# A change to a kernel

A Trainium2 kernel in raw Bass. Each change is traced through the code before it is run; then its result is given, and at the end why.

## The inputs

From the reference program:

~~~python
kernel_name = 'mk_prb_d1_jaxref_r4_dbcecd'
_drawn_inputs = setup_inputs
def setup_inputs(seed: int=0):
    np.random.seed(seed)
    _w = jnp.asarray
    def _L0_attn_setup():
        import jax, jax.numpy as jnp
        import numpy as np
        B, L, D_IN, D_OUT, H, WIN = (1, 512, 256, 256, 16, 64)
        D_H = D_OUT // H
        key = jax.random.key(seed)
        ks = jax.random.split(key, 5)
        s = 0.02
        return {'x': jax.random.normal(ks[0], (B, L, D_IN), dtype=jnp.float32), 'Wq': jax.random.normal(ks[1], (D_IN, D_OUT), dtype=jnp.float32) * s, 'Wk': jax.random.normal(ks[2], (D_IN, D_OUT), dtype=jnp.float32) * s, 'Wv': jax.random.normal(ks[3], (D_IN, D_OUT), dtype=jnp.float32) * s, 'Wo': jax.random.normal(ks[4], (D_OUT, D_IN), dtype=jnp.float32) * s}
    _L0_attn_in = _L0_attn_setup()
    def _L0_ffn_setup():
        import jax, jax.numpy as jnp
        import numpy as np
        EPS = 1e-06
        LN_EPS = 1e-05
        def _absmean_core(W):
            gamma = jnp.mean(jnp.abs(W)) + EPS
            Ws = W / gamma
            Wq = jnp.sign(Ws) * jnp.minimum(jnp.round(jnp.abs(Ws)), 1.0)
            return (Wq, gamma)
        @jax.custom_vjp
        def absmean(W):
            return _absmean_core(W)[0]
        def _absmean_fwd(W):
            Wq, gamma = _absmean_core(W)
            return (Wq, gamma)
        def _absmean_bwd(gamma, g):
            return (g / gamma,)
        absmean.defvjp(_absmean_fwd, _absmean_bwd)
        def layernorm(x, w, b, eps=LN_EPS):
            mu = jnp.mean(x, axis=-1, keepdims=True)
            var = jnp.mean((x - mu) ** 2, axis=-1, keepdims=True)
            return (x - mu) * jax.lax.rsqrt(var + eps) * w + b
        key = jax.random.key(seed)
        k1, k2, k3 = jax.random.split(key, 3)
        d, h = (256, 1024)
        B, T = (8, 512)
        return {'x': jax.random.normal(k1, (B, T, d), jnp.float32), 'W_fc': jax.random.normal(k2, (h, d), jnp.float32), 'ln_w': jnp.ones((h,), jnp.float32), 'ln_b': jnp.zeros((h,), jnp.float32), 'W_proj': jax.random.normal(k3, (d, h), jnp.float32)}
    _L0_ffn_in = _L0_ffn_setup()
    _d = {'L0_attn_x': _L0_attn_in['x'], 'L0_attn_Wq': _L0_attn_in['Wq'], 'L0_attn_Wk': _L0_attn_in['Wk'], 'L0_attn_Wv': _L0_attn_in['Wv'], 'L0_attn_Wo': _L0_attn_in['Wo'], 'L0_ffn_W_fc': _L0_ffn_in['W_fc'], 'L0_ffn_ln_w': _L0_ffn_in['ln_w'], 'L0_ffn_ln_b': _L0_ffn_in['ln_b'], 'L0_ffn_W_proj': _L0_ffn_in['W_proj']}
    _x0 = _d['L0_attn_x']
    _d['L0_attn_x'] = jax.random.normal(jax.random.fold_in(jax.random.key(seed), 1), (8, 512, 256), dtype=_x0.dtype)
    del _x0
    return _d
def setup_inputs(seed=0):
    import zlib
    import numpy as np
    out = dict(_drawn_inputs(seed))
    spreads = {'L0_ffn_ln_w': (1.0, 0.2), 'L0_ffn_ln_b': (0.0, 0.1)}
    factors = {'L0_attn_Wq': 8.0, 'L0_attn_Wk': 8.0, 'L0_attn_Wv': 8.0, 'L0_attn_Wo': 8.0}
    for name, (base, spread) in spreads.items():
        noise = np.random.default_rng([zlib.crc32(name.encode()), seed]).standard_normal(out[name].shape)
        drawn = base * np.exp(spread * noise) if base else spread * noise
        out[name] = jnp.asarray(drawn.astype(out[name].dtype))
    for name, factor in factors.items():
        out[name] = (out[name] * factor).astype(out[name].dtype)
    return out
~~~

## The kernel

This version passes the check below. Parts that the changes do not touch are left out, as marked.

~~~python
import concourse.bass as bass
from concourse import mybir
from contextlib import ExitStack
def attention_and_ternary_ffn(
    nc: bass.Bass,
    x: bass.AP,
    w_q: bass.AP,
    w_k: bass.AP,
    w_v: bass.AP,
    w_o: bass.AP,
    w_fc: bass.AP,
    ln_w: bass.AP,
# ... lines 13 to 15 left out
):
# ... lines 17 to 23 left out
    P = 128
    NB, L, D = x.shape
    HID = w_fc.shape[1]
    H = 16
    DH = D // H
    W = 64
    NT = L // P
    KD = D // P
    NH = HID // P
    NF = NH // 2
    NJ = L // W
    NP = H // 2
    HALF = NJ // 2
    VC = 2 * DH + 1
# ... lines 38 to 42 left out
    with ctx:
        def sb(name, shape, dt):
            return ctx.enter_context(nc.sbuf_tensor(name, shape, dt))
# ... lines 46 to 50 left out
        fc_t = sb("fc_t", [P, KD, HID], fp16)
# ... lines 52 to 54 left out
        lnw_s = sb("lnw_s", [P, NH], fp32)
# ... lines 56 to 66 left out
        ident = sb("ident", [P, P], fp32)
        ones = sb("ones", [P, P], fp32)
# ... lines 69 to 71 left out
        mask_k = sb("mask_k", [P, 2, P], bf16)
        bn6 = sb("bn6", [P, NT, 6], fp32)
        mv = sb("mv", [P, NT, 2], fp32)
        veps = sb("veps", [P, NT], fp32)
        rstd = sb("rstd", [P, NT], fp32)
        xn = sb("xn", [P, NT, D], fp32)
        res = sb("res", [P, NT, D], fp32)
        xt_hi = sb("xt_hi", [P, KD, L], fp16)
        xt_lo = sb("xt_lo", [P, KD, L], fp16)
        qk_split = sb("qk_split", [P, 2, KD, 2, L], fp16)
        q_stack = sb("q_stack", [P, NP, NJ, P], fp16)
# ... lines 83 to 98 stand in the diff
        p_parts = sb("p_parts", [P, 2, PB, NP, P], fp16)
        p_hi, p_lo = p_parts[:, 0], p_parts[:, 1]
        flat = p_parts[:].rearrange("p a s u n -> p (a s u n)")
        proj_t32 = flat[:, 0:2 * NH * D].bitcast(fp32).rearrange("p (k n) -> p k n", k=NH)
        below = flat[:, 2 * NH * D:3 * NH * D]
        w_raw = probs[:].rearrange("p s u n -> p (s u n)")[:, 0:4 * KD * D].rearrange("p (a k n) -> p a k n", a=4, k=KD)
        rden = sb("rden", [P, NJ, NP], fp32)
# ... lines 106 to 113 stand in the diff
        nrm2 = sb("nrm2", [P, NT], fp32)
        y_bufs = sb("y_bufs", [P, 3, NT, D], fp32)
        y_tmp, y_ffn, y_out = y_bufs[:, 0], y_bufs[:, 1], y_bufs[:, 2]
        proj_raw = y_bufs[:, 0:2].rearrange("p a t n -> p (a t) n")
        scratch = nc.dram_tensor("qk_scratch", [2, 2, D, L], fp16, kind="Internal").ap()
        big = [ctx.enter_context(nc.psum_tensor(f"big{i}", [P, 2, 512], fp32)) for i in range(3)]
        small = [ctx.enter_context(nc.psum_tensor(f"small{i}", [P, 512], fp32)) for i in range(2)]
        PER = {}
        def event(name, per, unit=1, ahead=0):
            PER[name] = (sem(name), per * unit, unit, per * unit if ahead else 0)
            return name
        x_loaded = event("x_loaded", 1, 16)
# ... lines 126 to 132 stand in the diff
        v_done = event("v_done", 1)
# ... lines 134 to 140 stand in the diff
        ct_done = event("ct_done", 2)
        wo_done = event("wo_done", NT)
        xt_hi_ready = event("xt_hi_ready", 1)
        qk_hi_ready = event("qk_hi_ready", 2)
        v_hi_ready = event("v_hi_ready", 1)
        gelu_ready = event("gelu_ready", NF)
        square_ready = event("square_ready", NF)
        exp_ready = event("exp_ready", NJ)
        p_hi_ready = event("p_hi_ready", NJ, ahead=1)
        ct_hi_ready = event("ct_hi_ready", 2)
        xn_ready = event("xn_ready", 1)
        veps_ready = event("veps_ready", 1)
        xt_ready = event("xt_ready", 1)
        qk_ready = event("qk_ready", 2)
        v_ready = event("v_ready", 1)
        g_hi_ready = event("g_hi_ready", NH)
# ... lines 157 to 164 stand in the diff
        rden_ready = event("rden_ready", NJ)
        ctx_ready = event("ctx_ready", NJ, ahead=1)
        ct_ready = event("ct_ready", 2, ahead=1)
# ... lines 168 to 182 stand in the diff
        pool_const = sem("pool_const")
        consts_ready = sem("consts_ready")
        dve_pre = sem("dve_pre")
# ... lines 186 to 199 left out
        def count(b, name, n):
            _, per, unit, start = PER[name]
            return b * per + (n * unit + start)
        def wait(eng, b, name, n):
            eng.wait_ge(PER[name][0], count(b, name, n))
        def sig(name):
            return PER[name][0], PER[name][2]
# ... lines 207 to 223 stand in the diff
                slot[j] = ring[i % len(ring)]
        def wait_slot(eng, b, order, i):
            mine = slot[order[i]]
# ... lines 227 to 241 stand in the diff
            def load_x(b):
                sp.dma_start(x_in[:], x[b].rearrange("(t p) d -> p t d", p=P)).then_inc(*sig(x_loaded))
            def write_scratch(b, s):
                for part, ready in enumerate((qk_hi_ready, qk_ready)):
                    wait(sp, b, ready, s + 1)
                    sp.dma_start(scratch[s, part].rearrange("(k p) n -> p k n", p=P),
                                 qk_split[:, s, :, part]).then_inc(*sig(scratch_written[s]))
            def load_stack(b, s):
                wait(sp, b, scratch_written[s], 2)
                for half in range(2):
                    for a in range(2):
                        for c in range(2):
                            r = half * 4 * DH + (a * 2 + c) * DH
                            src = scratch[s, a if s == 0 else c].rearrange("(u d i) n -> u d i n", u=2, d=DH)[half]
                            if s == 0:
                                src = src.rearrange("d i (j q) -> d (i j) q", q=W)
                                dst = q_stack[r:r + DH].rearrange("p i j (u q) -> p (i j) u q", u=2)[:, :, half]
                            else:
                                dst = k_stack[r:r + DH, :, W:]
                            sp.dma_start(dst, src).then_inc(*sig(stacks_loaded))
            def shift_values(b):
                for part, ready in enumerate((v_hi_ready, v_ready)):
                    wait(sp, b, ready, 1)
                    sp.dma_start(v_odd[0:W, part, 1:NT], v_even[W:P, part, 0:NT - 1]).then_inc(*sig(v_shifted))
# ... lines 266 to 272 stand in the diff
                wait(sp, b, y_ready, t + 1)
                sp.dma_start(out[b, t * P:(t + 1) * P, :], y_out[:, t]).then_inc(*sig(stored))
            load_x(0)
# ... lines 276 to 279 left out
            sp.dma_start(fc_raw, w_fc.rearrange("(k p) n -> p k n", p=P)).then_inc(fc_loaded, 16)
# ... lines 281 to 292 left out
            with sp.Fori(0, NB - 1) as b:
# ... lines 294 to 305 left out
                wait(sp, b, st_done, NJ)
# ... lines 307 to 316 left out
            last = NB - 1
# ... lines 318 to 321 left out
            wait(sp, last, stored, NT)
        @block.gpsimd
        def _(pool):
# ... lines 325 to 330 left out
            def token_rstd(b):
                wait(pool, b, veps_ready, 1)
                g.tensor_tensor(rstd[:], veps[:], expo[:], ALU.pow).then_inc(*sig(rstd_ready))
            def hidden_rstd(b):
                wait(pool, b, var_ready, 1)
                g.tensor_tensor(rstd2[:], var2[:], expo[:], ALU.pow).then_inc(*sig(rstd2_ready))
            def residual(b):
                wait(pool, b, x_loaded, 1)
# ... lines 339 to 356 stand in the diff
                                 pattern=[[1, P]], channel_multiplier=-1))
            step(g.memset(onehot[:], 0.0))
            oh = onehot[:].rearrange("p (a q) -> p a q", q=W)
            g.affine_select(out=oh, in_=oh, compare_op=ALU.not_equal, fill=1.0, base=0,
                            pattern=[[0, 2], [1, W]], channel_multiplier=-1).then_inc(onehot_ready, 1)
            pool.wait_ge(onehot_ready, 1)
            step(g.memset(q_stack[:].bitcast(u32), 0))
            step(g.memset(k_stack[:, :, 0:W].bitcast(u32), 0))
            token_rstd(0)
            step(g.memset(v_odd[0:W, :, 0], 0.0))
# ... lines 367 to 371 left out
            step(g.memset(ones[:], 1.0))
            step(g.memset(mask_q[:], 0.0))
            step(g.memset(mask_k[:], 0.0))
            for m in (mask_q[0:W].rearrange("p f u k -> p (f u) k"), mask_k[0:W]):
                n = m.shape[1]
                step(g.affine_select(out=m, in_=m, compare_op=ALU.is_gt, fill=NEG, base=0,
                                     pattern=[[0, n], [1, P]], channel_multiplier=-1))
                step(g.affine_select(out=m, in_=m, compare_op=ALU.is_ge, fill=NEG, base=W,
# ... lines 380 to 414 stand in the diff
            s = nc.scalar
            def xt_upper(b):
                wait(act, b, xt_done, 1)
                s.activation(xt_hi[:], slot["xt", 0][:], ACT.Copy).then_inc(*sig(xt_hi_ready))
            def qk_upper(b, i):
                wait(act, b, qk_done, i + 1)
                s.activation(qk_split[:, i, :, 0, :], slot["qk", i][:], ACT.Copy).then_inc(*sig(qk_hi_ready))
            def v_upper(b):
                wait(act, b, v_done, 1)
# ... lines 424 to 435 stand in the diff
                    wait(act, b, pv_done, j - PB + 1)
                st = slot["st", j][:].rearrange("p a (u n) -> p (a u) n", n=P)
                s.activation(probs[:, j % PB], st, ACT.Exp, scale=exp_scale[:, 0:1]).then_inc(*sig(exp_ready))
                s.activation(p_hi[:, j % PB], st, ACT.Exp, scale=exp_scale[:, 0:1]).then_inc(*sig(p_hi_ready))
            def context_upper(b, h):
                wait(act, b, ct_done, h + 1)
# ... lines 442 to 454 stand in the diff
                exp(b, 1)
                exp(b, 2)
                if front:
                    qk_upper(f, 0)
                exp(b, 3)
                if front:
                    qk_upper(f, 1)
                exp(b, 4)
                exp(b, 5)
# ... lines 464 to 490 stand in the diff
                         onehot[:, 0:W].unsqueeze(1).broadcast_to([P, NJ * H, W]), ACT.Copy).then_inc(shift_filled, 1)
            act.wait_ge(scales_ready, 1)
            for i in range(2):
                s.activation(w_hi[:, i], w_raw[:, i], ACT.Copy, scale=inv2[:, i:i + 1]).then_inc(w_hi_ready, 1)
            xt_upper(0)
            for i in range(2, 4):
                s.activation(w_hi[:, i], w_raw[:, i], ACT.Copy, scale=inv2[:, i:i + 1]).then_inc(w_hi_ready, 1)
# ... lines 498 to 509 stand in the diff
        @block.vector
        def _(dve):
            v = nc.vector
# ... lines 513 to 517 left out
            def link(ins, b, name, n):
                ins.then_inc(*sig(name))
                wait(dve, b, name, n)
            def statistics(b):
                wait(dve, b, x_loaded, 1)
                for t in range(NT):
                    last = v.bn_stats(bn6[:, t], x_in[:, t])
                link(last, b, ln_step, 1)
                v.memset(veps[:], 0.0)
                for t in range(NT):
                    last = v.bn_aggr(mv[:, t], bn6[:, t])
                link(last, b, ln_step, 2)
                v.tensor_scalar(veps[:], mv[:, :, 1], LN_EPS, None, ALU.add).then_inc(*sig(veps_ready))
            def normalize(b):
                wait(dve, b, rstd_ready, 1)
                for t in range(NT):
                    last = v.tensor_scalar(xn[:, t], x_in[:, t], mv[:, t, 0:1], rstd[:, t:t + 1],
                                           ALU.subtract, ALU.mult)
                last.then_inc(*sig(xn_ready))
            def xt_lower(b):
                wait(dve, b, xt_hi_ready, 1)
                v.tensor_tensor(xt_lo[:], slot["xt", 0][:], xt_hi[:], ALU.subtract).then_inc(*sig(xt_ready))
            def qk_lower(b, i):
                wait(dve, b, qk_hi_ready, i + 1)
                v.tensor_tensor(qk_split[:, i, :, 1, :], slot["qk", i][:], qk_split[:, i, :, 0, :],
                                ALU.subtract).then_inc(*sig(qk_ready))
            def v_lower(b):
                wait(dve, b, v_hi_ready, 1)
# ... lines 546 to 557 stand in the diff
                                AX.X, ALU.max, negate=True).then_inc(*sig(max_ready))
# ... lines 559 to 584 stand in the diff
                    wait(dve, b, res_ready, 1)
                v.scalar_tensor_tensor(out=y_tmp[:, t], in0=slot["proj", t][:, 0:D], scalar=rs2[:, t:t + 1],
                                       in1=res[:, t], op0=ALU.mult, op1=ALU.add).then_inc(*sig(proj_added))
# ... lines 588 to 598 stand in the diff
                v.reciprocal(rden[:, j], pv[:, :, 2 * DH]).then_inc(*sig(rden_ready))
                wait(dve, b, rden_ready, j + 1)
                for a in range(2):
                    part = slice(a * W, (a + 1) * W)
                    last = v.tensor_tensor(ctxn[part, j], pv[part, :, a * DH:(a + 1) * DH],
                                           rden[part, j].unsqueeze(2).broadcast_to([W, NP, DH]), ALU.mult)
                last.then_inc(*sig(ctx_ready))
            def context_lower(b, h):
                wait(dve, b, ct_hi_ready, h + 1)
                v.tensor_tensor(ct_lo[:].rearrange("p u (j q) -> p j u q", q=W)[:, h * HALF:(h + 1) * HALF],
                                slot["ct", h][:].rearrange("p (j u q) -> p j u q", u=2, q=W),
                                ct_hi[:].rearrange("p u (j q) -> p j u q", q=W)[:, h * HALF:(h + 1) * HALF],
                                ALU.subtract).then_inc(*sig(ct_ready))
            def add_attention(b, t):
                wait(dve, b, wo_done, t + 1)
                if t == 0:
                    wait(dve, b, stored, 0)
                    wait(dve, b, ffn_ready, NT)
                v.scalar_tensor_tensor(out=y_out[:, t], in0=slot["wo", t][:, 0:D], scalar=attn_scale[:, 0:1],
                                       in1=y_ffn[:, t], op0=ALU.mult, op1=ALU.add).then_inc(*sig(y_ready))
            def both(b, front):
# ... lines 620 to 682 stand in the diff
                            apply_absolute_value=True)
            dve.wait_ge(ln_loaded, 32)
            v.tensor_reduce(red[:, 4:5], lnw[:], AX.X, ALU.max, apply_absolute_value=True).then_inc(red_ready, 1)
# ... lines 686 to 695 left out
            def weight_lower(i):
                dve.wait_ge(w_hi_ready, i + 1)
                v.scalar_tensor_tensor(out=w_lo[:, i], in0=w_raw[:, i], scalar=inv2[:, i:i + 1],
                                       in1=w_hi[:, i], op0=ALU.mult, op1=ALU.subtract).then_inc(w_ready, 1)
# ... lines 700 to 715 left out
            bl = below.rearrange("p (k n) -> p k n", k=KD)
            link_pre(v.tensor_scalar(bl, fc_raw, ntheta[:, 0:1], None, ALU.is_lt))
            v.scalar_tensor_tensor(out=fc_t[:], in0=fc_raw, scalar=theta[:, 0:1], in1=bl,
                                   op0=ALU.is_gt, op1=ALU.subtract).then_inc(ternary_ready, 1)
            v_lower(0)
            dve.wait_ge(ternary_ready, 1)
            bl = below.rearrange("p (k n) -> p k n", k=NH)
            link_pre(v.tensor_scalar(bl, proj_raw, ntheta[:, 1:2], None, ALU.is_lt))
            v.scalar_tensor_tensor(out=proj_t32, in0=proj_raw, scalar=theta[:, 1:2], in1=bl,
# ... lines 725 to 737 stand in the diff
        @block.tensor
        def _(pe):
            mm = nc.tensor.matmul
            PARTS = ((0, 0), (0, 1), (1, 0))
            xt = (xt_hi, xt_lo)
            wt = (w_hi, w_lo)
            gt = (g_hi, g_lo)
            cts = (ct_hi, ct_lo)
            ps_hl = (p_hi, p_lo)
            def job(b, kind, n):
                ps = slot[kind, n]
                if kind == "xt":
                    wait(pe, b, xn_ready, 1)
                    for k in range(KD):
                        for t in range(NT):
                            last = nc.tensor.transpose(ps[:, k, t * P:(t + 1) * P], xn[:, t, k * P:(k + 1) * P],
                                                       ident[:])
                    last.then_inc(*sig(xt_done))
                elif kind == "qk":
                    if n == 0:
                        wait(pe, b, xt_ready, 1)
                    for m in range(KD):
                        i = 0
                        for k in range(KD):
                            for pw, px in PARTS:
                                last = mm(ps[:, m], wt[pw][:, n, k, m * P:(m + 1) * P], xt[px][:, k],
                                          start=(i == 0), stop=(i == 3 * KD - 1))
                                i += 1
                    last.then_inc(*sig(qk_done))
                elif kind == "v":
                    for t in range(NT):
                        i = 0
                        for k in range(KD):
                            for px, pw in PARTS:
                                last = mm(ps[:, t // 2, (t % 2) * D:(t % 2 + 1) * D],
                                          xt[px][:, k, t * P:(t + 1) * P], wt[pw][:, 2, k],
                                          start=(i == 0), stop=(i == 3 * KD - 1))
                                i += 1
# ... lines 776 to 786 stand in the diff
                elif kind == "sa":
                    if n == 0:
                        wait(pe, b, stacks_loaded, 16)
                    for a in range(2):
                        mm(ps[:, a], onehot[:], mask_q[:, 1 if n == 0 else 0].rearrange("p u k -> p (u k)"),
                           start=True, stop=False)
                        for u in range(4):
                            i = a * 4 + u
                            last = mm(ps[:, a, u * P:(u + 1) * P], q_stack[:, i, n],
                                      k_stack[:, i, n * W:n * W + P], start=False, stop=(u == 3))
                    last.then_inc(*sig(sa_done))
                elif kind == "mt":
                    wait(pe, b, max_ready, (n + 1) * HALF)
                    nc.tensor.transpose(ps[0:4 * NP, 0:P],
                                        negmax[:, n * HALF:(n + 1) * HALF].rearrange("p j u -> p (j u)"),
                                        ident[:]).then_inc(*sig(mt_done))
                elif kind == "st":
                    if n % HALF == 0:
                        wait(pe, b, shift_loaded[n // HALF], 3)
                    for a in range(2):
                        mm(ps[:, a], mask_k[:, 1 if n == 0 else 0], shift[:, n, a * 512:(a + 1) * 512],
                           start=True, stop=False)
                        for u in range(4):
                            i = a * 4 + u
# ... lines 811 to 823 stand in the diff
                    for i in range(NH):
                        for pg in range(2):
                            last = mm(ps[:, 0:D], gt[pg][:, i, n * P:(n + 1) * P], proj_t[:, i],
# ... lines 827 to 836 stand in the diff
                    for i in range(NP):
                        for k, (pp, pw) in enumerate(PARTS):
                            last = mm(ps[:, i * VC:(i + 1) * VC], ps_hl[pp][:, n % PB, i], vals[:, pw, n // 2, i],
                                      start=(k == 0), stop=(k == 2))
                    last.then_inc(*sig(pv_done))
                elif kind == "ct":
                    wait(pe, b, ctx_ready, (n + 1) * HALF)
                    for i in range(HALF):
                        last = nc.tensor.transpose(ps[:, i * P:(i + 1) * P],
                                                   ctxn[:, n * HALF + i].rearrange("p u d -> p (u d)"), ident[:])
                    last.then_inc(*sig(ct_done))
                elif kind == "wo":
                    wait(pe, b, ct_ready, n // 2 + 1)
                    i = 0
                    for u in range(2):
                        for pc, pw in PARTS:
                            last = mm(ps[:, 0:D], cts[pc][:, u, n * P:(n + 1) * P], wt[pw][:, 3, u],
                                      start=(i == 0), stop=(i == 5))
                            i += 1
                    last.then_inc(*sig(wo_done))
            def run(b, order):
                for i, (kind, n) in enumerate(order):
                    wait_slot(pe, b, order, i)
                    job(b + 1 if (kind, n) in FRONT and order is not FRONT else b, kind, n)
            pe.wait_ge(pool_const, 3)
            for i, (kind, n) in enumerate(FRONT):
# ... lines 863 to 868 left out
                wait_slot(pe, 0, FRONT, i)
                job(0, kind, n)
            pe.wait_ge(consts_ready, 1)
            pe.wait_ge(proj_t_ready, 1)
            for c, vec in enumerate((lnw, lnb)):
                for i in range(NH):
                    last = mm(small[0][0:1, c * D:(c + 1) * D], vec[:, i:i + 1], proj_t32[:, i],
                              start=(i == 0), stop=(i == NH - 1))
            last.then_inc(crow_done, 1)
# ... lines 878 to 915 left out
~~~

## The check

Each version is built for the chip and then run in the instruction-level simulator with its race detector on. The run must end, and the outputs must be finite and agree with the reference within bounds. A version can fail by a data race, a semaphore race, a deadlock, NaN or inf, wrong values, a read of memory that it has not written, or a refusal by the build. The simulator fills memory that was never written with NaN and refuses most reads of bytes that still belong to an earlier tile.

## Change 1, to the kernel above

~~~diff
--- before.py
+++ after.py
@@ -83,16 +83,14 @@
         k_stack = sb("k_stack", [P, NP, W + L], fp16)
         v_even = sb("v_even", [P, 2, NT, NP, VC], fp16)
         v_odd = sb("v_odd", [P, 2, NT, NP, VC], fp16)
-        gel = sb("gel", [P, NF, 2, L], fp32)
-        gsq = sb("gsq", [P, NF, 2, L], fp32)
-        fc_raw = gel[:, 0:NF // 2].rearrange("p i a n -> p (i a n)").rearrange("p (k n) -> p k n", k=KD)
-        gsum = sb("gsum", [P, 2, 2, L], fp32)
-        gsum2 = sb("gsum2", [P, 2, L], fp32)
+        gel = sb("gel", [P, NT, HID], fp32)
+        squares = sb("squares", [P, NT, HID], bf16)
+        gsum = sb("gsum", [P, 2, NT], fp32)
+        fc_raw = gel[:, 0:KD]
         g_hi = sb("g_hi", [P, NH, L], fp16)
         g_lo = sb("g_lo", [P, NH, L], fp16)
         negmax = sb("negmax", [P, NJ, NP], fp32)
-        mt = sb("mt", [4 * NP, 2, 3, P], bf16)
-        mt_left = sb("mt_left", [4 * NP, 2, 2, P], fp32)
+        mt = sb("mt", [4 * NP, 2, 2, P], bf16)
         shift = sb("shift", [P, NJ, NP * P], bf16)
         PB = 3
         probs = sb("probs", [P, PB, NP, P], fp32)
@@ -106,8 +104,8 @@
         ctxn = sb("ctxn", [P, NJ, NP, DH], fp32)
         ct_hi = sb("ct_hi", [P, 2, L], fp16)
         ct_lo = sb("ct_lo", [P, 2, L], fp16)
-        moments = sb("moments", [P, NT, 2], fp32)
         msq = sb("msq", [P, NT], fp32)
+        mean2 = sb("mean2", [P, NT], fp32)
         var2 = sb("var2", [P, NT], fp32)
         rstd2 = sb("rstd2", [P, NT], fp32)
         rs2 = sb("rs2", [P, NT], fp32)
@@ -126,7 +124,7 @@
         scratch_written = [event(f"scratch_written{s}", 2, 16) for s in range(2)]
         stacks_loaded = event("stacks_loaded", 16, 16)
         v_shifted = event("v_shifted", 4, 16)
-        shift_loaded = [event(f"shift_loaded{h}", 3, 16) for h in range(2)]
+        shift_loaded = [event(f"shift_loaded{h}", 2, 16) for h in range(2)]
         stored = event("stored", NT, 16, ahead=1)
         xt_done = event("xt_done", 1)
         qk_done = event("qk_done", 2)
@@ -134,7 +132,7 @@
         fc_done = event("fc_done", NF)
         sa_done = event("sa_done", NJ)
         mt_done = event("mt_done", 2)
-        mom_done = event("mom_done", 1)
+        gt_done = event("gt_done", NF)
         proj_done = event("proj_done", NT)
         st_done = event("st_done", NJ)
         pv_done = event("pv_done", NJ)
@@ -157,8 +155,6 @@
         g_ready = event("g_ready", NH)
         max_ready = event("max_ready", NJ, ahead=1)
         mt_ready = event("mt_ready", 2, ahead=1)
-        halves_ready = event("halves_ready", 1)
-        moments_ready = event("moments_ready", 1, ahead=1)
         var_ready = event("var_ready", 1)
         proj_added = event("proj_added", NT, ahead=1)
         ffn_ready = event("ffn_ready", NT)
@@ -168,15 +164,11 @@
         y_ready = event("y_ready", NT, ahead=1)
         ln_step = event("ln_step", 2)
         moment_step = event("moment_step", 3)
-        max_step = event("max_step", 6)
+        max_step = event("max_step", 2)
         res_ready = event("res_ready", 1)
         rstd_ready = event("rstd_ready", 1)
         rstd2_ready = event("rstd2_ready", 1)
-        SUMS = 2 * (NF - 1)
-        sum_ready = event("sum_ready", SUMS)
-        ON_POOL = (5,)
-        p_lo_pool = event("p_lo_pool", len(ON_POOL))
-        p_lo_dve = event("p_lo_dve", NJ - len(ON_POOL))
+        p_lo_ready = event("p_lo_ready", NJ)
         w_loaded = sem("w_loaded")
         fc_loaded = sem("fc_loaded")
         ln_loaded = sem("ln_loaded")
@@ -207,17 +199,19 @@
         def start_ahead(eng, *names):
             for name in names:
                 eng.sem_inc(PER[name][0], PER[name][3])
-        FRONT = [("xt", 0), ("qk", 0), ("qk", 1), ("v", 0), ("fc", 0), ("fc", 1), ("fc", 2), ("fc", 3)]
-        BOTH = [("sa", 0), ("sa", 1), ("sa", 2), ("sa", 3), ("sa", 4), ("mom", 0), ("mt", 0), ("sa", 5), ("sa", 6), ("sa", 7),
-                ("proj", 0), ("proj", 1), ("xt", 0), ("st", 0), ("st", 1), ("proj", 2), ("st", 2), ("mt", 1), ("qk", 0),
-                ("pv", 0), ("st", 3), ("qk", 1), ("st", 4), ("pv", 1), ("st", 5), ("pv", 2), ("st", 6), ("pv", 3), ("st", 7),
-                ("pv", 4), ("proj", 3), ("fc", 0), ("pv", 5), ("ct", 0), ("fc", 1), ("pv", 6), ("fc", 2), ("pv", 7), ("wo", 0),
-                ("fc", 3), ("wo", 1), ("ct", 1), ("v", 0), ("wo", 2), ("wo", 3)]
+        FRONT = [("xt", 0), ("qk", 0), ("qk", 1), ("v", 0), ("fc", 0), ("fc", 1), ("fc", 2), ("fc", 3), ("gt", 0), ("gt", 1)]
+        BOTH = [("sa", 0), ("sa", 1), ("sa", 2), ("gt", 2), ("sa", 3), ("gt", 3), ("sa", 4), ("mt", 0), ("sa", 5), ("sa", 6),
+                ("sa", 7), ("xt", 0), ("mt", 1), ("proj", 0), ("proj", 1), ("st", 0), ("st", 1), ("proj", 2), ("st", 2),
+                ("qk", 0), ("pv", 0), ("st", 3), ("qk", 1), ("pv", 1), ("st", 4), ("proj", 3), ("pv", 2), ("st", 5), ("pv", 3),
+                ("st", 6), ("pv", 4), ("st", 7), ("fc", 0), ("pv", 5), ("ct", 0), ("fc", 1), ("pv", 6), ("fc", 2), ("pv", 7),
+                ("wo", 0), ("wo", 1), ("fc", 3), ("ct", 1), ("v", 0), ("wo", 2), ("wo", 3), ("gt", 0), ("gt", 1)]
         BACK = [j for j in BOTH if j not in FRONT]
         READ_OUT = {"xt": xt_ready, "qk": qk_ready, "v": v_ready, "fc": gelu_ready, "sa": max_ready,
-                    "mt": mt_ready, "mom": moments_ready, "proj": proj_added, "st": p_hi_ready,
+                    "mt": mt_ready, "gt": g_ready, "proj": proj_added, "st": p_hi_ready,
                     "pv": ctx_ready, "ct": ct_ready, "wo": y_ready}
-        IN_BIG = ("xt", "qk", "v", "fc", "sa", "st")
+        IN_BIG = ("xt", "qk", "v", "fc", "sa", "st", "gt")
+        def emptied(kind, n):
+            return READ_OUT[kind], (2 * (n + 1) if kind == "gt" else n + 1)
         slot = {}
         for ring, is_big in ((big, True), (small, False)):
             for i, j in enumerate([j for j in BOTH if (j[0] in IN_BIG) == is_big]):
@@ -227,15 +221,15 @@
             ahead = [j for j in order[:i] if slot[j] is mine]
             if ahead:
                 kind, n = ahead[-1]
-                wait(eng, b + 1 if (kind, n) in FRONT and order is not FRONT else b, READ_OUT[kind], n + 1)
+                wait(eng, b + 1 if (kind, n) in FRONT and order is not FRONT else b, *emptied(kind, n))
             elif order is not FRONT:
                 backs = [j for j in BOTH if slot[j] is mine and j not in FRONT]
                 fronts = [j for j in BOTH if slot[j] is mine and j in FRONT]
                 kind, n = backs[-1]
-                assert PER[READ_OUT[kind]][3]
+                assert PER[READ_OUT[kind]][3] and kind != "gt"
                 wait(eng, b, READ_OUT[kind], n + 1 - PER[READ_OUT[kind]][1])
                 for kind, n in fronts:
-                    wait(eng, b, READ_OUT[kind], n + 1)
+                    wait(eng, b, *emptied(kind, n))
         block = ctx.enter_context(nc.Block())
         @block.sync
         def _(sp):
@@ -266,7 +260,7 @@
                     sp.dma_start(v_odd[W:P, part], v_even[0:W, part]).then_inc(*sig(v_shifted))
             def load_shift(b, h):
                 wait(sp, b, mt_ready, h + 1)
-                for c in range(3):
+                for c in range(2):
                     sp.dma_start(shift[W + c:W + c + 1, h * HALF:(h + 1) * HALF, :], mt[:, h, c, :]).then_inc(
                         *sig(shift_loaded[h]))
             def store(b, t):
@@ -339,18 +333,10 @@
                 wait(pool, b, proj_added, 0)
                 g.tensor_tensor(res[:], x_in[:], csum[:, 1:2, :].broadcast_to([P, NT, D]), ALU.add).then_inc(
                     *sig(res_ready))
-            def hidden_sum(b, n):
-                i, kind = n // 2 + 1, n % 2
-                src, ready = ((gel, gelu_ready), (gsq, square_ready))[kind]
-                wait(pool, b, ready, i + 1)
-                if i > 1:
-                    wait(pool, b, sum_ready, n - 1)
-                first = src[:, 0] if i == 1 else gsum[:, kind]
-                g.tensor_tensor(gsum[:, kind], first, src[:, i], ALU.add).then_inc(*sig(sum_ready))
             def lower_part(b, j):
                 wait(pool, b, p_hi_ready, j + 1)
                 g.tensor_tensor(p_lo[:, j % PB], probs[:, j % PB], p_hi[:, j % PB], ALU.subtract).then_inc(
-                    *sig(p_lo_pool))
+                    *sig(p_lo_ready))
             step(g.memset(ident[:], 0.0))
             step(g.memset(expo[:], -0.5))
             step(g.affine_select(out=ident[:], in_=ident[:], compare_op=ALU.not_equal, fill=1.0, base=0,
@@ -380,35 +366,24 @@
                                      pattern=[[0, n], [-1, P]], channel_multiplier=1))
             step(g.memset(mask_q[0:W, 1, :, 0:W], NEG))
             step(g.memset(mask_k[0:W, 1, 0:W], NEG))
-            g.memset(mask_k[W:W + 3, :, :], 1.0).then_inc(consts_ready, 1)
+            g.memset(mask_k[W:W + 2, :, :], 1.0).then_inc(consts_ready, 1)
             pool.wait_ge(consts_ready, 1)
             pool.wait_ge(red_ready, 2)
             g.partition_all_reduce(redall[:, 5:7], red[:, 5:7], P, bass.bass_isa.ReduceOp.add).then_inc(red_done, 1)
-            for n in range(SUMS):
-                hidden_sum(0, n)
             pool.wait_ge(csum_ready, 1)
             residual(0)
             with pool.Fori(0, NB - 1) as b:
-                for v in [count(b, name, n) for name, n in (
-                        (var_ready, 1), (halves_ready, 1), *((p_hi_ready, j + 1) for j in ON_POOL))] + [
-                        count(b + 1, name, n) for name, n in (
-                            (veps_ready, 1), (x_loaded, 1), (proj_added, 0), (gelu_ready, 2), (gelu_ready, 3),
-                            (gelu_ready, 4), (sum_ready, 1), (sum_ready, 2), (sum_ready, 3), (sum_ready, 4))]:
+                for v in [count(b, name, n) for name, n in ((var_ready, 1), *((p_hi_ready, j + 1) for j in range(NJ)))] + [
+                        count(b + 1, name, n) for name, n in ((veps_ready, 1), (x_loaded, 1), (proj_added, 0))]:
                     pool.compute_val(v)
+                token_rstd(b + 1)
                 hidden_rstd(b)
-                token_rstd(b + 1)
-                lower_part(b, 5)
-                wait(pool, b, halves_ready, 1)
-                hidden_sum(b + 1, 0)
-                hidden_sum(b + 1, 1)
-                hidden_sum(b + 1, 2)
-                hidden_sum(b + 1, 3)
-                hidden_sum(b + 1, 4)
-                hidden_sum(b + 1, 5)
+                for j in range(NJ):
+                    lower_part(b, j)
                 residual(b + 1)
             last = NB - 1
             hidden_rstd(last)
-            for j in ON_POOL:
+            for j in range(NJ):
                 lower_part(last, j)
         @block.scalar
         def _(act):
@@ -424,12 +399,13 @@
                 s.activation(v_even[:, 0, :, :, 0:2 * DH],
                              slot["v", 0][:].rearrange("p k (t i d) -> p (k t) i d", i=NP, d=2 * DH),
                              ACT.Copy).then_inc(*sig(v_hi_ready))
-            def gelu(b, i):
-                wait(act, b, fc_done, i + 1)
-                s.activation(gel[:, i], slot["fc", i][:], ACT.Gelu).then_inc(*sig(gelu_ready))
-            def square(b, i):
-                wait(act, b, gelu_ready, i + 1)
-                s.activation(gsq[:, i], gel[:, i], ACT.Square).then_inc(*sig(square_ready))
+            def gelu(b, t):
+                wait(act, b, fc_done, t + 1)
+                s.activation(gel[:, t], slot["fc", t][:].rearrange("p a n -> p (a n)"), ACT.Gelu,
+                             accum_out=gsum[:, 0, t:t + 1]).then_inc(*sig(gelu_ready))
+            def square(b, t):
+                wait(act, b, gelu_ready, t + 1)
+                s.activation(squares[:, t], gel[:, t], ACT.Square, accum_out=gsum[:, 1, t:t + 1]).then_inc(*sig(square_ready))
             def exp(b, j):
                 wait(act, b, st_done, j + 1)
                 if j >= PB:
@@ -442,13 +418,20 @@
                 s.activation(ct_hi[:].rearrange("p u (j q) -> p j u q", q=W)[:, h * HALF:(h + 1) * HALF],
                              slot["ct", h][:].rearrange("p (j u q) -> p j u q", u=2, q=W),
                              ACT.Copy).then_inc(*sig(ct_hi_ready))
-            def gelu_upper(b, i):
-                wait(act, b, gelu_ready, i + 1)
+            def gelu_upper(b, c):
+                wait(act, b, gt_done, c + 1)
                 for a in range(2):
-                    s.activation(g_hi[:, 2 * i + a], gel[:, i, a], ACT.Copy,
-                                 scale=lnw_s[:, 2 * i + a:2 * i + a + 1]).then_inc(*sig(g_hi_ready))
+                    i = 2 * c + a
+                    s.activation(g_hi[:, i], slot["gt", c][:, a], ACT.Copy, scale=lnw_s[:, i:i + 1]).then_inc(
+                        *sig(g_hi_ready))
             def both(b, front):
                 f = b + 1
+                square(b, 0)
+                square(b, 1)
+                square(b, 2)
+                gelu_upper(b, 2)
+                square(b, 3)
+                gelu_upper(b, 3)
                 if front:
                     xt_upper(f)
                 exp(b, 0)
@@ -464,27 +447,21 @@
                 exp(b, 6)
                 exp(b, 7)
                 if front:
-                    wait(act, b, g_ready, NH)
-                    wait(act, b, sum_ready, SUMS)
+                    wait(act, b, gt_done, NF)
+                    wait(act, b, var_ready, 1)
                     gelu(f, 0)
                 context_upper(b, 0)
                 if front:
                     gelu(f, 1)
+                    gelu(f, 2)
+                    gelu(f, 3)
+                context_upper(b, 1)
+                if front:
+                    wait(act, b, pv_done, NJ)
+                    v_upper(f)
                     wait(act, b, proj_done, NT)
                     gelu_upper(f, 0)
-                    square(f, 0)
-                    square(f, 1)
-                    gelu(f, 2)
                     gelu_upper(f, 1)
-                    gelu_upper(f, 2)
-                    square(f, 2)
-                    gelu(f, 3)
-                context_upper(b, 1)
-                if front:
-                    gelu_upper(f, 3)
-                    wait(act, b, pv_done, NJ)
-                    v_upper(f)
-                    square(f, 3)
             start_ahead(act, p_hi_ready)
             act.wait_ge(onehot_ready, 1)
             s.activation(shift[:].rearrange("p j (u q) -> p (j u) q", q=W),
@@ -498,12 +475,11 @@
             qk_upper(0, 0)
             qk_upper(0, 1)
             v_upper(0)
-            for i in range(NF):
-                gelu(0, i)
-                square(0, i)
+            for t in range(NT):
+                gelu(0, t)
             act.wait_ge(w_ready, 1)
-            for i in range(NF):
-                gelu_upper(0, i)
+            gelu_upper(0, 0)
+            gelu_upper(0, 1)
             with act.Fori(0, NB - 1) as b:
                 both(b, True)
             both(NB - 1, False)
@@ -546,12 +522,12 @@
                 v.tensor_tensor(v_even[:, 1, :, :, 0:2 * DH],
                                 slot["v", 0][:].rearrange("p k (t i d) -> p (k t) i d", i=NP, d=2 * DH),
                                 v_even[:, 0, :, :, 0:2 * DH], ALU.subtract).then_inc(*sig(v_ready))
-            def gelu_lower(b, i):
-                wait(dve, b, g_hi_ready, 2 * i + 2)
+            def gelu_lower(b, c):
                 for a in range(2):
-                    v.scalar_tensor_tensor(out=g_lo[:, 2 * i + a], in0=gel[:, i, a],
-                                           scalar=lnw_s[:, 2 * i + a:2 * i + a + 1], in1=g_hi[:, 2 * i + a],
-                                           op0=ALU.mult, op1=ALU.subtract).then_inc(*sig(g_ready))
+                    i = 2 * c + a
+                    wait(dve, b, g_hi_ready, i + 1)
+                    v.scalar_tensor_tensor(out=g_lo[:, i], in0=slot["gt", c][:, a], scalar=lnw_s[:, i:i + 1],
+                                           in1=g_hi[:, i], op0=ALU.mult, op1=ALU.subtract).then_inc(*sig(g_ready))
             def maximum(b, j):
                 wait(dve, b, sa_done, j + 1)
                 v.tensor_reduce(negmax[:, j], slot["sa", j][:].rearrange("p a (u k) -> p (a u) k", k=P),
@@ -559,26 +535,20 @@
             def split_maxima(b, h):
                 wait(dve, b, mt_done, h + 1)
                 row = slot["mt", h][0:4 * NP, 0:P]
-                link(v.tensor_copy(mt[:, h, 0], row), b, max_step, 3 * h + 1)
-                link(v.tensor_tensor(mt_left[:, h, 0], row, mt[:, h, 0], ALU.subtract), b, max_step, 3 * h + 2)
-                link(v.tensor_copy(mt[:, h, 1], mt_left[:, h, 0]), b, max_step, 3 * h + 3)
-                v.tensor_tensor(mt[:, h, 2], mt_left[:, h, 0], mt[:, h, 1], ALU.subtract).then_inc(*sig(mt_ready))
-            def add_halves(b):
-                wait(dve, b, sum_ready, SUMS)
-                v.tensor_tensor(gsum2[:], gsum[:, :, 0], gsum[:, :, 1], ALU.add).then_inc(*sig(halves_ready))
+                link(v.tensor_copy(mt[:, h, 0], row), b, max_step, h + 1)
+                v.tensor_tensor(mt[:, h, 1], row, mt[:, h, 0], ALU.subtract).then_inc(*sig(mt_ready))
             def hidden_moments(b):
-                wait(dve, b, mom_done, 1)
-                v.tensor_scalar(moments[:], slot["mom", 0][:, 0:2 * NT].rearrange("p (t a) -> p t a", a=2),
-                                1.0 / HID, None, ALU.mult).then_inc(*sig(moments_ready))
-                wait(dve, b, moments_ready, 1)
-                link(v.tensor_tensor(msq[:], moments[:, :, 0], moments[:, :, 0], ALU.mult), b, moment_step, 1)
-                link(v.tensor_tensor(var2[:], moments[:, :, 1], msq[:], ALU.subtract), b, moment_step, 2)
+                wait(dve, b, square_ready, NT)
+                link(v.scalar_tensor_tensor(out=msq[:], in0=gsum[:, 0], scalar=-1.0 / (HID * HID), in1=gsum[:, 0],
+                                            op0=ALU.mult, op1=ALU.mult), b, moment_step, 1)
+                link(v.scalar_tensor_tensor(out=var2[:], in0=gsum[:, 1], scalar=1.0 / HID, in1=msq[:],
+                                            op0=ALU.mult, op1=ALU.add), b, moment_step, 2)
+                v.tensor_scalar(mean2[:], gsum[:, 0], -1.0 / HID, None, ALU.mult)
                 v.tensor_scalar(var2[:], var2[:], 0.0, LN_EPS, ALU.max, ALU.add).then_inc(*sig(var_ready))
             def hidden_scales(b):
                 wait(dve, b, rstd2_ready, 1)
                 v.tensor_scalar(rs2[:], rstd2[:], pow2[:, 4:5], None, ALU.mult)
-                link(v.scalar_tensor_tensor(out=nrm2[:], in0=moments[:, :, 0], scalar=-1.0, in1=rstd2[:],
-                                            op0=ALU.mult, op1=ALU.mult), b, moment_step, 3)
+                link(v.tensor_tensor(nrm2[:], mean2[:], rstd2[:], ALU.mult), b, moment_step, 3)
             def add_projection(b, t):
                 wait(dve, b, proj_done, t + 1)
                 if t == 0:
@@ -588,11 +558,6 @@
                 wait(dve, b, proj_added, t + 1)
                 v.scalar_tensor_tensor(out=y_ffn[:, t], in0=csum[:, 0], scalar=nrm2[:, t:t + 1],
                                        in1=y_tmp[:, t], op0=ALU.mult, op1=ALU.add).then_inc(*sig(ffn_ready))
-            def lower_part(b, j):
-                if j not in ON_POOL:
-                    wait(dve, b, p_hi_ready, j + 1)
-                    v.tensor_tensor(p_lo[:, j % PB], probs[:, j % PB], p_hi[:, j % PB], ALU.subtract).then_inc(
-                        *sig(p_lo_dve))
             def scale_context(b, j):
                 wait(dve, b, pv_done, j + 1)
                 pv = slot["pv", j][:, 0:NP * VC].rearrange("p (u c) -> p u c", c=VC)
@@ -620,63 +585,53 @@
                 f = b + 1
                 maximum(b, 0)
                 maximum(b, 1)
-                add_halves(b)
                 maximum(b, 2)
+                if front:
+                    statistics(f)
                 maximum(b, 3)
+                gelu_lower(b, 2)
+                split_maxima(b, 0)
                 maximum(b, 4)
-                hidden_moments(b)
-                split_maxima(b, 0)
-                if front:
-                    statistics(f)
-                maximum(b, 5)
+                gelu_lower(b, 3)
                 if front:
                     wait(dve, b, xt_done, 1)
                     normalize(f)
+                maximum(b, 5)
+                hidden_moments(b)
                 maximum(b, 6)
+                maximum(b, 7)
+                split_maxima(b, 1)
+                if front:
+                    xt_lower(f)
                 hidden_scales(b)
-                maximum(b, 7)
                 add_projection(b, 0)
-                if front:
-                    xt_lower(f)
                 add_projection(b, 1)
                 add_projection(b, 2)
-                split_maxima(b, 1)
-                lower_part(b, 0)
-                lower_part(b, 1)
-                lower_part(b, 2)
                 if front:
                     qk_lower(f, 0)
                 scale_context(b, 0)
-                lower_part(b, 3)
                 if front:
                     qk_lower(f, 1)
                 scale_context(b, 1)
+                add_projection(b, 3)
                 scale_context(b, 2)
-                lower_part(b, 4)
                 scale_context(b, 3)
                 scale_context(b, 4)
-                add_projection(b, 3)
                 scale_context(b, 5)
-                lower_part(b, 6)
-                lower_part(b, 7)
                 context_lower(b, 0)
                 scale_context(b, 6)
-                if front:
-                    gelu_lower(f, 0)
                 scale_context(b, 7)
                 add_attention(b, 0)
-                if front:
-                    gelu_lower(f, 1)
-                    gelu_lower(f, 2)
                 add_attention(b, 1)
                 context_lower(b, 1)
                 if front:
-                    gelu_lower(f, 3)
+                    v_lower(f)
                 add_attention(b, 2)
-                if front:
-                    v_lower(f)
                 add_attention(b, 3)
-            start_ahead(dve, max_ready, mt_ready, moments_ready, proj_added, ctx_ready, ct_ready, y_ready)
+                if front:
+                    gelu_lower(f, 0)
+                    gelu_lower(f, 1)
+            start_ahead(dve, max_ready, mt_ready, proj_added, ctx_ready, ct_ready, y_ready)
             statistics(0)
             dve.wait_ge(w_loaded, 64)
             v.tensor_reduce(red[:, 0:4], w_raw.rearrange("p a k n -> p a (k n)"), AX.X, ALU.max,
@@ -725,13 +680,12 @@
                                    op0=ALU.is_gt, op1=ALU.subtract).then_inc(proj_t_ready, 1)
             dve.wait_ge(proj_t_ready, 1)
             v.tensor_copy(proj_t[:], proj_t32).then_inc(ternary_ready, 1)
-            gelu_lower(0, 0)
             dve.wait_ge(crow_done, 1)
             v.tensor_copy(crow[:], small[0][0:1, :]).then_inc(crow_ready, 1)
             dve.wait_ge(csum_done, 1)
             v.tensor_copy(csum[:].rearrange("p a n -> p (a n)"), small[1][:]).then_inc(csum_ready, 1)
-            for i in range(1, NF):
-                gelu_lower(0, i)
+            gelu_lower(0, 0)
+            gelu_lower(0, 1)
             with dve.Fori(0, NB - 1) as b:
                 both(b, True)
             both(NB - 1, False)
@@ -776,11 +730,10 @@
                     last.then_inc(*sig(v_done))
                 elif kind == "fc":
                     for a in range(2):
-                        m = 2 * n + a
                         i = 0
                         for k in range(KD):
                             for px in range(2):
-                                last = mm(ps[:, a], fc_t[:, k, m * P:(m + 1) * P], xt[px][:, k],
+                                last = mm(ps[:, a], xt[px][:, k, n * P:(n + 1) * P], fc_t[:, k, a * L:(a + 1) * L],
                                           start=(i == 0), stop=(i == 2 * KD - 1))
                                 i += 1
                     last.then_inc(*sig(fc_done))
@@ -811,13 +764,13 @@
                             last = mm(ps[:, a, u * P:(u + 1) * P], k_stack[:, i, n * W:n * W + P],
                                       q_stack[:, i, n], start=False, stop=(u == 3))
                     last.then_inc(*sig(st_done))
-                elif kind == "mom":
-                    wait(pe, b, halves_ready, 1)
-                    for t in range(NT):
-                        for c in range(2):
-                            last = mm(ps[:, 2 * t + c:2 * t + c + 1], gsum2[:, c, t * P:(t + 1) * P],
-                                      ones[:, 0:1], start=True, stop=True)
-                    last.then_inc(*sig(mom_done))
+                elif kind == "gt":
+                    wait(pe, b, gelu_ready, NT)
+                    for a in range(2):
+                        for t in range(NT):
+                            last = nc.tensor.transpose(ps[:, a, t * P:(t + 1) * P],
+                                                       gel[:, t, (2 * n + a) * P:(2 * n + a + 1) * P], ident[:])
+                    last.then_inc(*sig(gt_done))
                 elif kind == "proj":
                     if n == 0:
                         wait(pe, b, g_ready, NH)
@@ -827,10 +780,7 @@
                                       start=(i == 0 and pg == 0), stop=(i == NH - 1 and pg == 1))
                     last.then_inc(*sig(proj_done))
                 elif kind == "pv":
-                    if n in ON_POOL:
-                        wait(pe, b, p_lo_pool, ON_POOL.index(n) + 1)
-                    else:
-                        wait(pe, b, p_lo_dve, n + 1 - sum(j < n for j in ON_POOL))
+                    wait(pe, b, p_lo_ready, n + 1)
                     if n == 0:
                         wait(pe, b, v_shifted, 4)
                     vals = v_odd if n % 2 == 0 else v_even
~~~

### Trace

1. The hunks, in order.
- Buffers: `gel` becomes `[P, NT, HID]` fp32, `gsq` gives way to `squares` (bf16), `gsum` becomes `[P, 2, NT]`, `fc_raw = gel[:, 0:KD]`, `mt` goes from 3 terms to 2, `mt_left` and `moments` go, and `mean2` arrives.
- Events: `shift_loaded` drops from 3 to 2 per batch. `mom_done` becomes `gt_done` (4). `halves_ready`, `moments_ready`, `sum_ready` and the two `p_lo_*` events go, `p_lo_ready` (8) arrives, and `max_step` becomes 2.
- Orders: `FRONT` and `BOTH` take `gt` jobs in the big ring, and `emptied` counts two `g_ready` per `gt`.
- SP: `load_shift` loops `range(2)`.
- Pool: the hidden sums go, `lower_part` runs for all 8 blocks, and `mask_k[W:W + 2]` is set to ones.
- ACT: `gelu` and `square` use `accum_out`, and `gelu_upper` reads PSUM `gt`.
- DVE: `gelu_lower` reads `gt`, `split_maxima` has two terms, `hidden_moments` is rewritten, and `both` is reordered.
- PE: `fc` is transposed in its roles, `mom` is replaced by `gt`, and `pv` waits on `p_lo_ready`.

2. Space and shapes. `gel` holds 4*1024*4 = 16384 bytes per partition, as before (4*2*512*4). `squares` takes 8192 against 16384 for `gsq`, and the old sums go, so the total shrinks. `fc_raw` is `[P, 2, 1024]`, which fits its load `"(k p) n -> p k n"`.

3. Prologue use of `gel`. Can `gelu(0, 0)` overwrite `fc_raw` while it is still read? `gelu` waits for `fc_done`, and the `fc` matmul takes `fc_t`, which is computed from `fc_raw`. The `ternary_ready` wait of PE probably lies in the omitted lines 863 to 868. The printed chain is through the data, and the missing wait is not guessed at.

4. Big ring, in `BOTH` order: sa0 0, sa1 1, sa2 2, gt2 0, sa3 1, gt3 2, sa4 0, sa5 1, sa6 2, sa7 0, xt 1, st0 2, st1 0, st2 1, qk0 2, st3 0, qk1 1, st4 2, st5 0, st6 1, st7 2, fc0 0, fc1 1, fc2 2, fc3 0, v 1, gt0 2, gt1 0.
- In `FRONT`, gt0 on slot 2 follows fc2 (`gelu_ready` 3), and gt1 on slot 0 follows fc3 (`gelu_ready` 4).
- ACT issues all four `gelu(0, t)` before any `gelu_upper`, so those waits are met.
- DVE reaches `gelu_lower(0, 0)` after `csum_done`. Neither gt0 nor gt1 needs DVE's `g_ready`, so the prologue has no cycle here.

5. Batch 0, first trips. sa0 on slot 0 waits for `p_hi_ready` at 0*8 + (6 - 8) + 8 = 6, covered by the head start of 8, and for gt1's `g_ready` at 4, given by the two prologue `gelu_lower` calls. gt2 follows sa0 (`max_ready`). sa4 follows gt2, so it needs `g_ready` 6. ACT gives `g_hi_ready` 6 from `gelu_upper(b, 2)`, which needs `gt_done` 3. DVE issues `gelu_lower(b, 2)` after `maximum(b, 3)`, and sa3 does not depend on sa4. PE goes on to sa4 and mt0, and `split_maxima(b, 0)` then finds `mt_done`.

6. Middle of batch 0. DVE does `maximum(b, 4)`, `gelu_lower(b, 3)`, then `normalize(f)`, which needs `rstd_ready`. Pool issues `token_rstd(b + 1)` first, and `statistics(f)` has already run, so that is met. sa6 follows gt3 through `g_ready` 8. xt follows sa5 and needs `xn_ready`, which `normalize(f)` gives. mt1 needs `max_ready` 8, and both `maximum(b, 6)` and `maximum(b, 7)` come before `split_maxima(b, 1)`. proj0 on small 0 follows mt0, and proj1 on small 1 follows mt1. PE therefore arrives at st0.

7. `mean2` is written with no increment. Is its read in `hidden_scales` ordered? The next instruction on DVE raises `var_ready`, Pool waits for it and raises `rstd2_ready`, and DVE waits for that. The Trainium skill states that VectorE's queue is strict FIFO, so the later completion stands behind the earlier one; `wait(dve, b, rstd2_ready, 1)` closes it.

8. The two-term maximum. A shift error of bf16 residual size is common to a query's scores and its denominator column, so it cancels in the quotient. Row W+2 of `mask_k` stays at 0.0 from the memset, and the matching `shift` row is zero from `onehot`, so no unwritten value enters.

9. The wait of st0. Does every reader of `shift_loaded` follow the drop to two DMAs?
- Event: `event(f"shift_loaded{h}", 2, 16)` gives `PER` = (sem, 32, 16, 0).
- Increments: `for c in range(2)` with `.then_inc(*sig(shift_loaded[h]))` gives 2*16 = 32 per batch and half.
- Reader, in the tensor block, between the hunks at 776 and 811 and so unchanged: `wait(pe, b, shift_loaded[n // HALF], 3)`.
- `count(0, shift_loaded[0], 3)` = 0*32 + (3*16 + 0) = 48.

The semaphore stands at 32 after both DMAs of batch 0, and PE asks for 48. Before the change it was 3*16 = 48 against a wait of 48.

10. Can batch 1 supply the missing 16? `load_shift(1, 0)` first does `wait(sp, b, mt_ready, h + 1)`, whose count is 1*2 + 1 + 2 = 5. `mt_ready` starts at 2 and batch 0 adds 2, giving 4. The fifth needs `split_maxima(1, 0)`, which waits for `mt_done` 3, from PE's mt0 of batch 1. That job stands behind st0 of batch 0 in PE's program, and the wait blocks PE. SP is also held: its loop has `wait(sp, b, st_done, NJ)`, which needs st0 to st7. No other printed line raises `shift_loaded`. PE, SP, ACT (`exp(b, 0)` on `st_done`) and DVE (the remaining projections and `scale_context`) all end up waiting, so the cycle does not open on any schedule.

11. Remaining places. `pv` waits for `p_lo_ready` n+1, and Pool raises it once per j in order, on SBUF operands only, which suits an engine with no PSUM port. `gelu(f, 0)` waits for `gt_done` 4 and `var_ready` before it overwrites `gel` and `gsum`; ACT's squares are earlier on its own queue, and `hidden_moments` had waited for them. `accum_out` targets are fp32. `gelu_lower` reads PSUM after `g_hi_ready` for the same `i`, while ACT may be reading the other half of that `gt` slot, which is the next bank (512 fp32 fill one bank), so no shared bank is touched at once.

12. Weighing. The orders of the `gt` jobs, the sums and the moments hold in the printed lines. The wait for three units on `shift_loaded` is certain on every schedule: PE is expected to stop at st0 of batch 0 with the semaphore at 32 and the wait at 48. Nothing printed fails earlier, so a deadlock is forecast.

Verdict before the run: it deadlocks (chance of passing: 3 in 100).

### Result

The version deadlocked.

~~~text
DeadlockException: Deadlock detected!
simulate(): machine quiescent with 51 timeline(s) still parked — deadlock:
  core 0 I-1399: parked on SemWait { wait: SyncWait { sync_type: semaphore, id: 105, ant_name: Some("shift_loaded0"), wait_mode: sem_ge_reg, wait_value: None, wait_reg: Some("PE_tmp_1396") }, receive_overhead_ns: 29 }
  core 0 I-1417: 
~~~

## Trying a fix

Step 9 found it: I-1399, parked on shift_loaded0 through PE_tmp_1396, fits st0's wait for 48 against 32. The printed text shows no threshold and is cut at I-1417. The PE wait must ask for two units, as the two-term split intends; the same line serves both halves.

~~~diff
--- before.py
+++ after.py
@@ -756,5 +756,5 @@
                 elif kind == "st":
                     if n % HALF == 0:
-                        wait(pe, b, shift_loaded[n // HALF], 3)
+                        wait(pe, b, shift_loaded[n // HALF], 2)
                     for a in range(2):
                         mm(ps[:, a], mask_k[:, 1 if n == 0 else 0], shift[:, n, a * 512:(a + 1) * 512],
~~~

The count becomes b*32 + 32, exactly what the two DMAs of each half supply, so st0 and st4 start only after both rows have landed. The next batch's DMAs follow `mt_ready`, which stands behind these waits. No space or event changes. The remaining risk is a fault behind st0, in the reordered `proj`, `pv` and `gt` jobs or the accumulated sums; followed through the printed lines, those waits open. Chance of passing: 90 in 100.

The patched version passed the check.

The run confirms that the single line was the fault in the simulator: the patched version ends and its outputs agree; it was not run on a chip. The patch cures the fault. The wait still covers both rows that the change writes, and nothing is given up. No other place needed mending. That the waits behind `st0` open rested partly on left-out SP lines, which the pass settles for the version as a whole, not for each hunk alone.

## Why change 1 failed

The rule comes from the code: the units waited for must not exceed those raised before the waiter can go on. In the kernel before the change, three DMAs of 16 raised the 48 that the same wait asked for. Lowering the event and the loop left that count behind in PE's program. A chip would hang too (not run); the Trainium skill lists unsatisfiable semaphore waits among the causes of hangs.

The trace in hindsight. Step 9 decided it, and step 10 closed the escape through batch 1; the parked wait bears out both. Step 3 rested on left-out lines for PE's wait on `ternary_ready`, and step 10 partly on the printed `st_done` wait among omitted SP lines. Step 7 draws completion order from a strict FIFO queue, which the skill states for the queue. The patched version settles for the simulator the doubts on the `gt` slots, `mean2` and the two-term maxima, since it differs from the failing version only in that wait. No second fault showed.

To carry over. When a change lowers the number of DMAs or signals behind an event, recompute every wait on that event, those in unchanged lines of other engines included, against the units that are now raised before the waiter can go on.
